# A change to a kernel

A Trainium2 kernel in raw Bass. Each change is traced through the code before it is run; then its result is given, and at the end why.

## The inputs

The reference program's inputs, by name, type and shape:

~~~text
x: float32 [3125, 256]
src: int32 [50000]
dst: int32 [50000]
L0_gnn_W1: float32 [3, 256, 256]
L0_gnn_b1: float32 [3, 256]
L0_gnn_W2: float32 [3, 256, 256]
L0_gnn_b2: float32 [3, 256]
L0_gnn_eps: float32 [3]
L0_gnn_gamma: float32 [3, 256]
L0_gnn_beta: float32 [3, 256]
L0_mix_w_qkv: float32 [256, 768]
L0_mix_b_qkv: float32 [768]
L0_mix_norm_g: float32 [256]
L0_mix_norm_b: float32 [256]
L0_mix_w_fc1: float32 [256, 768]
L0_mix_b_fc1: float32 [768]
L0_mix_w_fc2: float32 [768, 256]
L0_mix_b_fc2: float32 [256]
L0_ffn_router_w: float32 [8, 256]
L0_ffn_w1: float32 [8, 256, 256]
L0_ffn_b1: float32 [8, 256]
L0_ffn_w2: float32 [8, 256, 256]
L0_ffn_b2: float32 [8, 256]
~~~

## The kernel

This version passes the check below. Parts that the changes do not touch are left out, as marked.

~~~python
import math
import concourse.bass as bass
from concourse import mybir
from contextlib import ExitStack
def pipelined(eng, steps, count, unroll=2, head=2):
    lag = max(l for l, _ in steps)
    start = -(-(lag + head) // unroll) * unroll
    end = count // unroll * unroll
    def peeled(i):
        for l, fn in steps:
            if 0 <= i - l < count:
                fn(i - l, (i - l) % unroll, (i - l) // unroll)
    for i in range(start):
        peeled(i)
    with eng.Fori(start // unroll, end // unroll) as turn:
        for u in range(unroll):
            for l, fn in steps:
                slot = (u - l) % unroll
                back = (u - l - slot) // unroll
                fn(turn * unroll + (u - l), slot, turn + back)
    for i in range(end, count + lag):
        peeled(i)
P_TOK, N_EXP = 125, 8
TOKEN_GROUPS = [12, 13]
def units_of(tiles):
    return (2 * tiles * P_TOK + N_EXP * 127) // 128
def graph_block_kernel(nc, x, src, dst, gW1, gb1, gW2, gb2, geps, ggamma, gbeta,
                       w_qkv, b_qkv, norm_g, norm_b, w_fc1, b_fc1, w_fc2, b_fc2,
                       router_w, e_w1, e_b1, e_w2, e_b2, out, h_dram, acc_dram, xs_drams, ys_drams):
    fp32 = mybir.dt.float32
    i32 = mybir.dt.int32
    u8 = mybir.dt.uint8
    fp16 = mybir.dt.float16
    fp8 = mybir.dt.float8e4
    ALU = mybir.AluOpType
    ACT = mybir.ActivationFunctionType
    AX = mybir.AxisListType
    N, D = x.shape
    E = src.shape[0]
    L = gW1.shape[0]
    X = router_w.shape[0]
    F = w_fc1.shape[1]
    P = 125
    NT = N // P
    KD = D // 128
    KF = F // 128
    HD = 64
    ET = E // P
    CH = 4 * P
    NC = -(-N // CH)
    EPS = 1e-5
    KW = 17
    WIN = 128 * KW
    NG = -(-NT // 4)
    NI = 4 * NG
    MAGIC = 1.5 * 2 ** 23
    HALF = NT // 2 + 1
    assert NT * P == N and ET * P == E and NT == 4 * (NG - 1) + 1 and L == 3
    GROUPS = [(sum(TOKEN_GROUPS[:g]), n) for g, n in enumerate(TOKEN_GROUPS)]
    UNITS = [units_of(n) for n in TOKEN_GROUPS]
    group_of = [g for g, n in enumerate(TOKEN_GROUPS) for _ in range(n)]
    unit_base = [sum(UNITS[:g]) for g in range(len(GROUPS))]
    unit_group = [g for g, n in enumerate(UNITS) for _ in range(n)]
    NUNIT = sum(UNITS)
    UW = 4 * D + KD
    XS = 6
    ctx = ExitStack()
    with ctx:
        ctx.enter_context(nc.allow_non_contiguous_dma(reason="biases as columns, a few hundred elements"))
        def sb(name, shape, dt=fp32):
            return ctx.enter_context(nc.sbuf_tensor(name, shape, dt))
        def sem(name):
            return ctx.enter_context(nc.semaphore(name))
        def sems(name, n=2):
            return [ctx.enter_context(nc.semaphore(f"{name}{i}")) for i in range(n)]
        TABLE = -(-NT * NT * P // 4)
        HS = NT * D
        ident = sb("ident", [128, 128])
        zT = sb("zT", [128, KD, N])
        HsA = sb("HsA", [P, NT, 2, D], fp16)
        arena = sb("arena", [128, TABLE + HS])
        rows_area = sb("rows_area", [128, NT * (D + 1)])
        tokens = sb("tokens", [128, NT * D])
        work = sb("work", [128, 4440])
        small = sb("small", [128, 330])
        def carve(area, at=0, end=None):
            where = [at]
            end = area.shape[1] if end is None else end
            def take(parts, *shape, dt=fp32):
                n = 1
                for d in shape:
                    n *= d
                words = n if dt in (fp32, i32) else (n + 1) // 2
                v = area[0:parts, where[0]:where[0] + words]
                where[0] += words
                assert where[0] <= end, (where, end)
                if dt != fp32:
                    v = v.bitcast(dt)[:, 0:n]
                if len(shape) == 2:
                    v = v.rearrange("p (a b) -> p a b", a=shape[0])
                if len(shape) == 3:
                    v = v.rearrange("p (a b c) -> p a b c", a=shape[0], b=shape[1])
                return v
            return take
        take = carve(small)
        eps8 = take(128, L)
        half = take(128, 1)
        st = take(P, 4, 6)
        mv = take(P, NT, 2)
        ve = take(P, NT)
        rs = take(P, NT)
        st2 = take(P, 2, 6)
        mv2 = take(P, 2, 2)
        ve2 = take(P, 2)
        rs2 = take(P, 2)
        b1c = take(128, KD)
        sorted_ok = take(1, 1)
        rkcol = take(128, 1)
        badcol = take(128, 1)
        bad_f = take(1, 2)
        bad = take(1, 1, dt=i32)
        rwT = take(128, KD, X)
        euler = take(P, 13)
        lead = take(P, NT)
        expd = take(P, NT)
        wrec = take(P, NT)
        hrow = rows_area[0:P, :].rearrange("p (t d) -> p t d", t=NT)
        table8 = arena[0:P, 0:TABLE].bitcast(fp8)
        table = table8[:, 0:NT * NT * P].rearrange("p (j i d) -> p j i d", j=NT, i=NT)
        table_words = arena[0:P, 0:TABLE].bitcast(i32)
        HsB = arena[0:P, TABLE:TABLE + HS].bitcast(fp16).rearrange("p (t a d) -> p t a d", t=NT, a=2)
        x_all = tokens[0:P, :].rearrange("p (t d) -> p t d", t=NT)
        tok = x_all
        take = carve(work)
        pre = take(P, 2, D)
        tTs = take(128, 2, KD, P)
        tTt = take(128, 3, KD, P)
        W1 = take(128, KD, D)
        W2 = take(128, KD, D)
        b2bc = take(P, D)
        gabc = take(P, D)
        bebc = take(P, D)
        folded = carve(work, 3554)(P, 489, dt=i32)
        logits = take(P, NT, X)
        wts = take(P, 2, NT)
        posf = take(P, 2, NT)
        pos = take(P, 2, NT, dt=i32)
        picks = take(P, NT * X, dt=fp16)
        trie = take(128, 128, dt=fp16)
        ones_e = take(128, 128, dt=fp16)
        rank8 = take(P, X)
        tri8 = take(P, X, X)
        pre8 = take(P, X, X)
        te = take(P, 4, X)
        QM = max(UNITS)
        iota_q = take(1, QM)
        unit_e = take(1, QM)
        units = take(1, len(GROUPS), QM, dt=i32)
        TM = max(TOKEN_GROUPS)
        rt = [zT[0:P, 0, k * TM * X:(k + 1) * TM * X].rearrange("p (t x) -> p t x", x=X) for k in range(4)]
        tops = zT[0:P, 1, 0:4 * TM].rearrange("p (a t) -> p a t", a=4)
        below_q = zT[0:1, 1, 4 * TM:4 * TM + QM * X].rearrange("p (q x) -> p q x", x=X)
        assert 4 * TM * X <= 3 * P + 125 and 4 * TM + QM * X <= 4 * P
        take = carve(arena)
        ones_row = take(1, 128)
        hmT = take(128, 2, KD, P)
        gT = take(128, 2, KF, P)
        wqkv = take(128, KD, 3 * D)
        bqkv = take(1, 3 * D)
        bqcol = take(128, KD)
        fc1 = take(128, KD, F)
        fc2 = take(128, KF, D)
        ngcol = take(128, KD)
        nbcol = take(128, KD)
        bf1 = take(128, KF)
        b1p = take(128, KF)
        bf2 = take(P, D)
        Gs = take(128, KD, D + 1)
        grow = take(1, D + 1)
        Ts = take(128, KD, D)
        trow = take(1, D)
        attn = take(128, KD, 128)
        attnT = take(128, KD, 128)
        amax = take(128, KD)
        asum = take(128, KD)
        arec = take(128, KD)
        wqT = take(128, KD, D)
        Mw = take(128, KD, D)
        crow = take(1, D)
        cbc = take(P, D)
        mpre = take(P, 2, D)
        mxn = take(P, 2, D)
        base = take(P, 2, D)
        dst_all = take(P, ET, dt=i32)
        dst_allf = take(P, ET)
        dst_next = take(P, 1, dt=i32)
        dst_nextf = take(P, 1)
        ones_col = take(P, ET)
        cmp_ = take(P, ET)
        cnt = take(P, NT)
        lo = take(1, NT + 1)
        span = take(1, NT)
        sflag = take(1, 4)
        start_f = take(1, NT)
        start_i = take(1, NT, dt=i32)
        wsrc = take(128, NT * KW, dt=i32)
        wdst = take(128, NT * KW, dt=i32)
        wsf = take(128, NT * KW)
        wdf = take(128, NT * KW)
        wbase = take(128, NT * KW)
        wt1 = take(128, NT * KW)
        wt2 = take(128, NT * KW)
        valid = take(128, NT * KW)
        take = carve(tokens, 0, 20 * D)
        s1d = take(128, NT, KW, 2, dt=fp16)
        s0d = take(128, NT, KW, 2, dt=fp16)
        d0d = take(128, NT, KW, 2, dt=fp16)
        iotai = take(128, NI, dt=fp16)
        iota0 = take(128, 128, dt=fp16)
        iota1 = take(128, 128, dt=fp16)
        tri = take(128, 128, dt=fp16)
        ones16 = take(128, 128, dt=fp16)
        OV = take(128, 2, KW, 2 * NI, dt=fp16)
        OR = take(128, KW, 128, dt=fp16)
        rk = take(128, 2, KW)
        rkd = take(128, 2, KW, 2, dt=fp16)
        rkm = take(128, KW)
        Vd = take(128, 2, NG * 8, 2, dt=fp16)
        oh = take(128, 2, 8, 128, dt=fp16)
        take = carve(arena, TABLE + 19 * D)
        OH = take(128, 2, (KW + 1) * NI, dt=fp16)
        S2 = take(128, (KW + 2) * NI, dt=fp16)
        S4 = take(128, 2, KW * NI, dt=fp16)
        OHR = take(128, KW, NI, dt=fp16)
        WALL = TABLE + HS - X * UW
        wall = arena[:, WALL:].rearrange("p (x w) -> p x w", x=X)
        LATE = -(-(TABLE - WALL) // UW)
        take = carve(arena, 0, WALL)
        xs = take(128, XS, D)
        xT = take(128, 2, KD, 128)
        gTe = take(128, 2, KD, 128)
        wcur = take(128, 3, UW)
        ys = take(128, XS, D)
        yg = take(P, 4, 2, D)
        b2all = take(128, X, D)
        take = carve(tokens)
# ... lines 247 to 249 left out
        take = carve(rows_area)
# ... lines 251 to 501 left out
        def _(pe):
# ... lines 503 to 568 left out
            def mix_xf(t):
                if t:
                    pe.wait_ge(m_pre, t)
                for k in range(KD):
                    i = mm(bank[2][0:P, 0:D], lhsT=zT[:, k, tile_cols(t)], rhs=Mw[:, k, :], start=(k == 0), stop=(k == KD - 1))
# ... lines 574 to 666 left out
            def mlp1(l, t):
# ... lines 668 to 675 left out
                for m in range(KD):
                    for k in range(KD):
                        i = mm(bank[6][:, tile_cols(m)], lhsT=W1[:, k, m * 128:(m + 1) * 128],
                               rhs=zT[:, k, tile_cols(t)], start=(k == 0), stop=(k == KD - 1))
# ... lines 680 to 812 left out
            with pe.If(slow):
                pe.sem_inc(q_go, 1)
                pe.wait_ge(q_go, 5)
                for l in range(L):
# ... lines 817 to 842 left out
                    with pe.Fori(0, NT) as t:
                        pe.wait_ge(q_mlp, ((l * NT + t) * SM + 1) * 16 + 16)
                        alone(pe)
                        for m in range(KD):
                            for k in range(KD):
                                i = mm(bank[0][:, tile_cols(m)], lhsT=W1[:, k, m * 128:(m + 1) * 128],
                                       rhs=zT[:, k, rows_of(t)], start=(k == 0), stop=(k == KD - 1))
# ... lines 850 to 877 left out
        def _(dve):
# ... lines 879 to 1091 left out
            def first_add(t):
                end = t == NT - 1
                w, at = (1, t) if end else (2, t - t % 2)
                for f in ((0, 1) if end else (t % 2,)):
                    dve.wait_ge(d_first, t + 1 + f * end)
                    sums = zT[:, f, tile_cols(at, w)]
                    v.scalar_tensor_tensor(sums, sums, eps8[:, 0:1], bank[4 + f][:, 0:w * P], ALU.mult, ALU.add).then_inc(a_first, 1)
            def add_sums(l, piece):
# ... lines 1100 to 1105 left out
                part = zT[:, f, tile_cols(4 * c, w)]
# ... lines 1107 to 1193 left out
            def place(g):
# ... lines 1195 to 1198 left out
                tiles, cum, begin = te[:, 1, :], te[:, 2, :], te[:, 3, :]
                step(v.tensor_scalar(te[:, 0, :], total, 63.5, 1.0 / 128, ALU.add, ALU.mult))
                step(v.tensor_scalar(te[:, 0, :], te[:, 0, :], MAGIC, None, ALU.add))
                step(v.tensor_scalar(tiles, te[:, 0, :], MAGIC, None, ALU.subtract))
                step(v.tensor_tensor(pre8[:, :, :], tri8[:, :, :], by_row(tiles, X), ALU.mult))
                step(v.reduce_sum(cum, pre8[:, :, :], AX.X))
# ... lines 1205 to 1342 left out
            with dve.If(slow):
                dve.sem_inc(q_go, 1)
                dve.wait_ge(q_go, 5)
                for l in range(L):
                    with dve.Fori(0, NT) as t:
                        dve.wait_ge(q_z, ((l * NT + t) * 3 + 2) * 16 + 16)
                        alone(dve)
                        v.tensor_copy(zT[:, :, rows_of(t)], bank[0][:, 0:KD * P].rearrange("p (k n) -> p k n", k=KD)).then_inc(q_z, 16)
# ... lines 1351 to 1355 left out
                    for f in range(KD):
# ... lines 1357 to 1364 left out
                        for c in range(NC):
                            w = min(CH, N - c * CH)
                            v.scalar_tensor_tensor(zT[:, f, c * CH:c * CH + w], zT[:, f, c * CH:c * CH + w],
# ... lines 1368 to 1411 left out
        def _(act):
# ... lines 1413 to 1415 left out
            def z0(t):
                act.wait_ge(s_xT, t + 1)
                a.activation(zT[:, :, tile_cols(t)], bank[t % 2][:, 0:KD * P].rearrange("p (k n) -> p k n", k=KD), ACT.Copy).then_inc(s_zT, 1)
# ... lines 1419 to 1485 left out
            def z_next(l, t):
                n = l * NT + t
                act.wait_ge(l_hT, n + 1)
                a.activation(zT[:, :, tile_cols(t)], bank[7 if l == 0 else 5][:, 0:KD * P].rearrange("p (k n) -> p k n", k=KD), ACT.Copy).then_inc(l_zT, 1)
# ... lines 1490 to 1567 left out
        def _(pool):
# ... lines 1569 to 1645 left out
            def token_constants():
                pool.wait_ge(g_bad, 1)
                g.memset(euler[:, :], math.e)
                g.iota(iota_q[:, :], pattern=[[1, QM]], base=0, channel_multiplier=0, allow_small_or_imprecise_dtypes=True)
# ... lines 1650 to 1683 left out
                if turn > first_end + 6:
                    for t, k in waiting[:n]:
                        scatter(t, k)
                    del waiting[:n]
            for turn in range(TURNS):
                for t in due(0, turn - 1):
                    ln_rs(0, t)
                    if t:
                        h_low(0, t - 1)
                    if t == NT - 1:
                        h_low(0, t)
                for l in (1, 2):
                    for t in due(l, turn - 1):
                        ln_rs(l, t)
                some_scatters(2, turn)
                for t in due(2, turn - 2):
                    tok_rs(t)
                some_scatters(2, turn)
                for t in due(1, turn - 1):
                    h_low(1, t)
                for l in (1, 2):
                    for t in due(l, turn + 1):
                        hb(l, t)
                if turn == AT[2]:
                    token_constants()
                if turn == first_end + 6:
                    second_weight(0)
                if turn == UNIT_AT - 1:
                    some_scatters(len(waiting), turn)
            second_weight(1)
            for t in range(GROUPS[1][0], NT):
                for k in range(2):
                    scatter(t, k)
            for t in range(NT):
                tok_acc(t)
            for t in range(NT):
                gather(t)
            pool.wait_ge(g_bad, 1)
            slow = pool.value_load(bad[0:1, 0:1], min_val=0, max_val=1)
            with pool.If(slow):
                pool.sem_inc(q_go, 1)
                pool.wait_ge(q_go, 5)
                pool.dma_start(src_sb[:, :], src.rearrange("(p t) -> p t", p=P)).then_inc(q_tab, 16)
                pool.dma_start(dst_sb[:, :], dst.rearrange("(p t) -> p t", p=P)).then_inc(q_tab, 16)
                g.iota(iota_n, pattern=[[1, N]], base=0, channel_multiplier=0,
                       allow_small_or_imprecise_dtypes=True).then_inc(q_iota, 1)
                pool.wait_ge(q_tab, 32)
                for l in range(L):
                    pool.wait_ge(q_z, (l + 1) * NT * 48 + 16)
                    for f in range(KD):
                        def edge_rows(t, s, turn):
                            if not (isinstance(t, int) and t < 2):
                                pool.wait_ge(q_mm, (l * KD + f) * ET + t - 1)
                            alone(pool)
                            g.tensor_copy(idx[:, s:s + 1], src_sb[:, bass.ds(t, 1)]).then_inc(q_idx, 1)
                            pool.wait_ge(q_idx, (l * KD + f) * ET + t + 1)
                            alone(pool)
                            g.indirect_dma_start(out=rows[:, s, :], out_offset=None, in_=h_dram,
                                                 in_offset=bass.IndirectOffsetOnAxis(ap=idx[:, s:s + 1], axis=0)).then_inc(q_row[s], 16)
                        if l or f:
                            pool.wait_ge(q_mm, (l * KD + f) * ET)
                        pipelined(pool, [(0, edge_rows)], ET)
                    with pool.Fori(0, NT) as t:
                        pool.wait_ge(q_mlp, ((l * NT + t) * SM + 8) * 16 + 16)
                        g.tensor_scalar(ve[:, 0:1], mv[:, 0, 1:2], EPS, None, ALU.add).then_inc(q_mlp, 16)
                        pool.wait_ge(q_mlp, ((l * NT + t) * SM + 9) * 16 + 16)
                        g.tensor_tensor(rs[:, 0:1], ve[:, 0:1], half[0:P, :], ALU.pow).then_inc(q_mlp, 16)
                with pool.Fori(0, NT) as t:
                    pool.wait_ge(q_moe, (t * SX + 5) * 16 + 16)
                    g.tensor_scalar(ve[:, 0:1], mv[:, 0, 1:2], EPS, None, ALU.add).then_inc(q_moe, 16)
                    pool.wait_ge(q_moe, (t * SX + 6) * 16 + 16)
                    g.tensor_tensor(rs[:, 0:1], ve[:, 0:1], half[0:P, :], ALU.pow).then_inc(q_moe, 16)
                    pool.wait_ge(q_moe, (t * SX + 25) * 16 + 16)
                    g.tensor_tensor(s_col[:, 5:6], euler[:, 0:1], s_col[:, 4:5], ALU.pow).then_inc(q_moe, 16)
_INS = ['x', 'src', 'dst', 'L0_gnn_W1', 'L0_gnn_b1', 'L0_gnn_W2', 'L0_gnn_b2', 'L0_gnn_eps', 'L0_gnn_gamma',
        'L0_gnn_beta', 'L0_mix_w_qkv', 'L0_mix_b_qkv', 'L0_mix_norm_g', 'L0_mix_norm_b', 'L0_mix_w_fc1',
        'L0_mix_b_fc1', 'L0_mix_w_fc2', 'L0_mix_b_fc2', 'L0_ffn_router_w', 'L0_ffn_w1', 'L0_ffn_b1',
        'L0_ffn_w2', 'L0_ffn_b2']
def kernel(**inputs):
    import numpy as _np
# ... lines 1764 to 1770 stand in the diff
        arrays[f"in_{name}"] = a
        args.append(nc.dram_tensor(f"in_{name}", a.shape, _mybir.dt.from_np(a.dtype), kind="ExternalInput").ap())
    shape = tuple(inputs['x'].shape)
    fp32 = _mybir.dt.float32
    args.append(nc.dram_tensor("out_x", shape, fp32, kind="ExternalOutput").ap())
    args.append(nc.dram_tensor("h_rows", shape, fp32, kind="Internal").ap())
    args.append(nc.dram_tensor("acc_rows", shape, fp32, kind="Internal").ap())
    for name in ("xs", "ys"):
        args.append([nc.dram_tensor(f"{name}_rows{g}", (128 * units_of(n), shape[1]), fp32, kind="Internal").ap()
                     for g, n in enumerate(TOKEN_GROUPS)])
    graph_block_kernel(nc, *args)
    r = _run(nc, [arrays], core_ids=[0])
    return r.results[0]["out_x"]
~~~

## The check

Each version is built for the chip and then run in the instruction-level simulator with its race detector on. The run must end, and the outputs must be finite and agree with the reference within bounds. A version can fail by a data race, a semaphore race, a deadlock, NaN or inf, wrong values, a read of memory that it has not written, or a refusal by the build. The simulator fills memory that was never written with NaN and refuses most reads of bytes that still belong to an earlier tile.

## Change 1, to the kernel above

~~~diff
--- before.py
+++ after.py
@@ -1764,7 +1764,7 @@
     import concourse.bacc as _bacc
     from concourse import mybir as _mybir
     from concourse.bass_utils import run_bass_kernel_spmd as _run
-    nc = _bacc.Bacc("TRN2", target_bir_lowering=False, num_devices=1, dynamic_dma_scratch_size=2048)
+    nc = _bacc.Bacc("TRN2", target_bir_lowering=False, num_devices=1, dynamic_dma_scratch_size=4096)
     arrays, args = {}, []
     for name in _INS:
         a = _np.ascontiguousarray(inputs[name])
~~~

### Trace

1. The diff has one hunk. In `kernel`, `dynamic_dma_scratch_size=2048` becomes `4096` in the `_bacc.Bacc(...)` call. No instruction, semaphore, PSUM bank, shape or index changes. The only thing touched is the space set aside for DMA descriptors, and so the SBUF left to the tensors.

2. The Trainium skill's page on SBUF gives 224 KiB active per partition, with the descriptor scratch taken off that amount per partition (16 KiB there, leaving about 208 KiB). The parameter is therefore read as bytes per partition, and the change costs 2048 more bytes on each. The limit is 229376 bytes.

3. The dimensions come first. `TOKEN_GROUPS = [12, 13]` gives NT = 25, and the assert `NT == 4 * (NG - 1) + 1` agrees with NG = 7. P = 125, so N = 3125. For D, `first_add` covers f = 0 and 1 with `bank[4 + f]`, which suggests KD = 2 and D = 256. The `work` carve tests this: pre 512, tTs 500, tTt 750, W1 512, W2 512 and three rows of 256 make 3554, exactly the literal in `carve(work, 3554)`. D = 256 holds.

4. `TABLE = -(-NT * NT * P // 4)` is the ceiling of 78125 / 4, which is 19532. `HS = NT * D` is 6400.

5. The bytes per partition of each `sb` call:
   - ident: 128 words, 512
   - zT: 2 * 3125 words, 25000
   - HsA: 25 * 2 * 256 fp16, 25600
   - arena: 25932 words, 103728
   - rows_area: 25 * 257 words, 25700
   - tokens: 6400 words, 25600
   - work: 4440 words, 17760
   - small: 330 words, 1320

6. The running sum is 512, 25512, 51112, 154840, 180540, 206140, 223900, 225220. Before the change, 225220 + 2048 = 227268, leaving 2108 bytes. After it, 225220 + 4096 = 229316, leaving 60 bytes with every tensor packed end to end.

7. Do 60 bytes survive alignment? Three tensors ahead of the last are not multiples of 32 bytes. zT, 25000, is 8 past a multiple and needs 24 more; arena, 103728, needs 16; rows_area, 25700, needs 28. Those gaps add 68. With starts on 32-byte boundaries, `small` ends at 225288, and with the scratch at 229384, which is 8 past the limit. Rounding `small` up as well, by 24, gives 229408, which is 32 past. The printed lines do not state the raw allocator's granularity, so this overflow is conditional. With packing to 4 bytes the printed tensors fit.

8. Is anything else resident? All the carves are views of these tensors and cost nothing. Lines 247 to 249 and 251 to 501 are left out, and names such as `src_sb`, `rows`, `idx`, `s_col` and `iota_n` are defined there. Whether any of them is a separate `sb` call cannot be read. Any separate allocation above 60 bytes, or any constants kept by the builder beyond that, would exceed the limit. Under the old size the same items had 2108 bytes, so the old version passing does not bound them to 60.

9. Could a larger scratch disturb the run instead? The pool queue's `g.indirect_dma_start(...)` and `pool.dma_start(...)` use software descriptors. The Trainium skill's page on hangs names too many descriptors for the carveout as a cause of a hang, so a larger carveout does not reduce ring capacity. `pool.wait_ge(q_tab, 32)` still follows two increments of 16, and `q_row[s]` still rises by 16 per gather. No wait target moves.

10. Could addresses shift so that tensors overlap? The tensors are allocated through `ctx.enter_context(nc.sbuf_tensor(...))` and all stay live in one ExitStack. Every aliasing view is relative to its own area. A shift of base by 2048 bytes is a multiple of 32 and keeps each start's element alignment and all overlaps inside `arena`, `tokens` and `work`. No race or wrong value follows.

11. Only space remains. The printed tensors plus the scratch leave 60 bytes in the best packing and overrun by 8 bytes with 32-byte starts, before any unprinted resident tensor. A refusal for lack of SBUF would come during allocation, before any simulation. The forecast is that the build runs out of space, with the real uncertainty being tight packing and nothing else allocated; in that case the kernel would behave as before.

Verdict before the run: the build refuses it (chance of passing: 27 in 100).

### Result

The version was refused by the build.

~~~text
AssertionError: ran out of SBUF while allocating tensor small (dt.float32[128, 330]); need 1320B, have 1152B (base=228192, top=229344)
  line 1781, in kernel: graph_block_kernel(nc, *args)
  line 85, in graph_block_kernel: small = sb("small", [128, 330])
  line 71, in sb: return ctx.enter_context(nc.sbuf_tensor(name, shape, dt))
~~~

## Trying a fix

Steps 7 and 11 found this shortage; the message puts it at 168 bytes, 1320 needed for `small` against 1152 between base 228192 and top 229344. The printed carve of `small` takes only 260 of 330 words, so its unclaimed tail can pay for the larger scratch.

~~~diff
--- before.py
+++ after.py
@@ -83,5 +83,5 @@
         tokens = sb("tokens", [128, NT * D])
         work = sb("work", [128, 4440])
-        small = sb("small", [128, 330])
+        small = sb("small", [128, 260])
         def carve(area, at=0, end=None):
             where = [at]
~~~

At 260 words `small` needs 1040 bytes and leaves 112 of the 1152. Its takes reach 148 words at `rs2`, 172 at `rwT`, 185 at `euler` and 260 at `wrec`, so the assert in `take` holds with equality. The risks are a left-out view of `small` past word 260, or a later allocation above the remaining space. The scratch stays at 4096, and no instruction or semaphore changes. Chance of passing: 88 in 100.

The patched version passed the check.

The run confirms that 260 words suffice for `small` with the scratch at 4096, and that no left-out view or allocation defeats the cut. It does not show the least cut that would do, and the version was not run on a chip. The patch cures the fault, adds no order and keeps the whole change. It gives up the 70 spare words of `small`, so another take there would trip the assert.

## Why change 1 failed

The rule comes from the Trainium skill's SBUF size table and from the message: tensors and descriptor scratch share one partition's active space, and a tensor that no longer fits is refused at its allocation. Before the change the scratch was 2048 bytes smaller, so `small` had 3200 bytes of room. That slack alone protected its declaration of 330 words.

On a chip. The build refuses this version, so no program exists and nothing reaches a chip.

The trace in hindsight. The forecast was right. Steps 5 to 7 decided it: the sizes sum to 225220, the 32-byte gaps add 68, and with the scratch the end is 229384, 8 past 229376.

Step 2 is false in its limit for the tensors, since the allocator's top lies 32 bytes lower. The 60 spare bytes of steps 6 and 11 rest on that limit; under the real top 28 remain, so step 7's statement about packing to 4 bytes holds for the printed tensors alone. The overruns of 8 and 32 bytes in steps 7 and 11 are 40 and 64 against that top. With 160 bytes held here, 32 at the top and likely 128 below `small`, even the tight packing overruns, by 100 bytes. The 2108 bytes of steps 6 and 8 are too high: under the old size 1880 were left after `small`, with all that lies below it counted.

Step 7 rested on a guess about granularity, and step 8 left open whether anything unprinted was resident. The base bounds the two together without separating them: 32-byte rounding gives 228064, and on that reading 128 more bytes lie below `small`.

The trace summed the `sb` calls but not the takes within `small`. That second sum shows the unused tail of `small`, which the patched version gives back.

To carry over. When a change enlarges the DMA scratch or a tensor of a kernel whose SBUF is nearly full, add up every `sb` tensor in bytes with each rounded to 32, add the scratch, and treat a margin of tens of bytes as none, since this builder likely held 160 more.
